# A change to a kernel

A Trainium2 kernel in raw Bass. Each change is traced through the code before it is run; then its result is given, and at the end why.

## The inputs

From the reference program:

~~~python
kernel_name = 'mk_seq_postln_d2_jaxref_r8_8f329f'
~~~

The reference program's inputs, by name, type and shape:

~~~text
L0_attn_x: float32 [2, 1024, 256]
L0_attn_w_qkv: float32 [256, 768]
L0_attn_w_out: float32 [256, 256]
L0_attn_ln_scale: float32 [16]
L0_attn_ln_bias: float32 [16]
L0_ffn_gate_w: float32 [2, 256]
L0_ffn_w_gate: float32 [2, 1024, 256]
L0_ffn_w_up: float32 [2, 1024, 256]
L0_ffn_w_down: float32 [2, 256, 1024]
L1_attn_Wq: float32 [256, 256]
L1_attn_bq: float32 [256]
L1_attn_Wk: float32 [256, 256]
L1_attn_bk: float32 [256]
L1_attn_Wv: float32 [256, 256]
L1_attn_bv: float32 [256]
L1_attn_Wo: float32 [256, 256]
L1_attn_bo: float32 [256]
L1_ffn_gate_w: float32 [256, 32]
L1_ffn_wg: float32 [32, 256, 96]
L1_ffn_wu: float32 [32, 256, 96]
L1_ffn_wd: float32 [32, 96, 256]
L1_ffn_sg: float32 [256, 192]
L1_ffn_su: float32 [256, 192]
L1_ffn_sd: float32 [192, 256]
~~~

## The kernel

This version passes the check below. Parts that the changes do not touch are left out, as marked.

~~~python
from contextlib import ExitStack
import numpy as np
import concourse.bass as bass
from concourse import mybir
F32 = mybir.dt.float32
F32R = mybir.dt.float32r
BF16 = mybir.dt.bfloat16
ALU = mybir.AluOpType
ACT = mybir.ActivationFunctionType
X_AXIS = mybir.AxisListType.X
XY_AXES = mybir.AxisListType.XY
P = 128
BATCH, SEQ, CH = 2, 1024, 256
TILES = SEQ // P
ALL_TILES = BATCH * TILES
KB = CH // P
BANK = 512
QCH = 512
EPS = 1e-5
WEIGHTS_AHEAD = 2
MASKED = -1e30
class Engine:
    def __init__(self, sem, one_by_one=False):
        self.sem, self.count, self.queue = sem, 0, []
        self.one_by_one = one_by_one
    def __call__(self, issue, *waits):
        if self.one_by_one and self.count:
            waits += ((self.sem, self.count),)
        self.count += 1
        self.queue.append((issue, tuple(flat(waits)), True))
        return (self.sem, self.count)
    def quiet(self, issue, *waits):
        self.queue.append((issue, tuple(flat(waits)), False))
    def play(self, eng):
        reached = {}
        for issue, waits, signals in self.queue:
            for sem, value in waits:
                if reached.get(sem, 0) < value:
                    eng.wait_ge(sem, value)
                    reached[sem] = value
            inst = issue(eng)
            if signals:
                inst.then_inc(self.sem, 1)
def flat(waits):
    for w in waits:
        if w is None:
            continue
        if isinstance(w, list):
            yield from flat(w)
        else:
            yield w
class Ring:
    def __init__(self, n):
        self.readers, self.at = [None] * n, 0
    def take(self):
        slot = self.at
        self.at = (self.at + 1) % len(self.readers)
        return slot, self.readers[slot]
    def give(self, slot, *tokens):
        self.readers[slot] = list(tokens)
def copy_on_pool(eng, out, in_):
    return eng.tensor_scalar(out, in_, 1.0, 0.0, ALU.mult, ALU.add)
class AttentionShape:
    def __init__(self, heads, softmax):
        self.heads, self.softmax = heads, softmax
        self.d = CH // heads
        self.rows = 32 if softmax else 64
        self.heads_per_group = P // self.rows
        self.groups = heads // self.heads_per_group
        self.quads = heads // 4
        self.groups_per_quad = 4 // self.heads_per_group
        self.v_row = heads * (self.d + 1) + 32
def build_program(nc, ins, out):
    ctx = ExitStack()
    with ctx:
        def sb(name, shape, dt=F32, stack=ctx):
            return stack.enter_context(nc.sbuf_tensor(name, shape, dt))
        def sem(name):
            return ctx.enter_context(nc.semaphore(name))
        pe, act, dve = (Engine(sem(f"{n}_done")) for n in ("pe", "act", "dve"))
        pool = Engine(sem("pool_done"), one_by_one=True)
        sync = Engine(None)
        def load(name, dst, src, *waits):
            s = sem(f"loaded_{name}")
            sync.quiet(lambda e: e.dma_start(dst, src).then_inc(s, 16), *waits)
            return (s, 16)
        def fence():
            return [(e.sem, e.count) for e in (pe, act, dve, pool)]
        psum = ctx.enter_context(nc.psum_tensor("psum", [P, 8 * BANK], F32))
        pairs = Ring(3)
        o_read = [None, None]
        x = sb("x", [P, ALL_TILES, CH])
        stage = sb("stage", [P, 3072])
        ident = sb("ident", [P, P])
        ident_bf = sb("ident_bf", [P, P], BF16)
        later = sb("later", [P, 2, P])
        later_bf = sb("later_bf", [P, 2, P], BF16)
        ln_stats = sb("ln_stats", [P, ALL_TILES, 6])
        ln_mean_var = sb("ln_mean_var", [P, ALL_TILES, 2])
        ln_sd = sb("ln_sd", [P, ALL_TILES])
        ln_rstd = sb("ln_rstd", [P, ALL_TILES])
        x_dram = ins["x"].rearrange("b (t p) c -> p (b t) c", p=P)
        out_dram = out.rearrange("b (t p) c -> p (b t) c", p=P)
        ident_in = load("ident", ident[:], ins["ident"])
        x_ready = [None] * (ALL_TILES // 4)
        for c in range(ALL_TILES // 4):
            x_ready[c] = load(f"x{c}", x[:, 4 * c:4 * c + 4, :], x_dram[:, 4 * c:4 * c + 4, :])
        later_in = load("later", later[:], ins["later"])
        mask_ready = [dve(lambda e: e.tensor_copy(ident_bf[:], ident[:]), ident_in),
                      dve(lambda e: e.tensor_copy(later_bf[:], later[:]), later_in)]
        def split(src, hi, lo, src_ready, free=None):
            t = pool(lambda e: copy_on_pool(e, hi, src), src_ready, free)
            return pool(lambda e: e.tensor_tensor(lo, src, hi.bitcast(F32), ALU.subtract), t)
        def products(dst, lhs, rhs, last=True, first=True):
            terms = []
            for (lh, ll), (rh, rl) in zip(lhs, rhs):
                terms += [(lh, rh), (lh, rl), (ll, rh)]
            return [(lambda e, a=a, b=b, s=first and i == 0, z=last and i == len(terms) - 1:
                     e.matmul(dst, a, b, start=s, stop=z)) for i, (a, b) in enumerate(terms)]
        def to_channels(src, hi, lo, src_ready, free):
            slot, slot_free = pairs.take()
# ... lines 122 to 135 left out
        def layernorm(c, ready):
# ... lines 137 to 148 left out
            return done[-1]
        def zero(dst, *waits):
            rows, n = dst.shape
            return act(lambda e: e.activation(dst, ident[0:rows, 0:1].to_broadcast([rows, n]), ACT.Copy, scale=0.0),
                       ident_in, *waits)
        stage_free = [None]
        def attention(layer, shape, start):
            s = ExitStack()
            H, d, R = shape.heads, shape.d, shape.rows
            HG = shape.heads_per_group
            def buf(name, sh, dt=F32):
                return sb(f"{name}{layer}", sh, dt, s)
# ... lines 161 to 180 left out
            ROTATING = 6
            def rotated(u, which):
                return probs[:, u // 2, 2 * (u % 2) + which, :]
            def masked_k(slot):
                return km[:, slot] if slot < 2 else xt[:, :].rearrange("p (h n) -> p h n", h=4)
            def pieces(rows, slot):
                return rows[:, slot, :].rearrange("p (t h f) -> p t h f", t=TILES, h=HG)
# ... lines 188 to 196 left out
                             wo_lo[:, :, :].rearrange("p k n -> p (k n)"), wo_in, start)
            stage_free[0] = wo_ready
            v_ones = pool(lambda e: e.memset(v[:], 1.0), start)
            rows_clear = [dve(lambda e: e.memset(q_rows[:].bitcast(F32), 0.0), start),
                          dve(lambda e: e.memset(k_rows[:].bitcast(F32), 0.0), start),
                          [zero(km[:, i, h, :], start) for i in range(2) for h in range(4)]]
            if shape.softmax:
                rows_clear.append(dve(lambda e: e.memset(
                    pieces(k_rows, 0)[:, :, :, 3 * d:3 * d + 2].bitcast(F32), 1.0), rows_clear[1]))
                neg_max = buf("neg_max", [P, 2, TILES, 4])
                flat_ao = ao[0:2].rearrange("p t n -> p (t n)")
                bias, bias_low = flat_ao[:, 0:4 * CH], flat_ao[:, 4 * CH:8 * CH]
                bias_rows = buf("bias_rows", [2, 4 * CH], F32R)
                pick = buf("pick", [2, 2])
                ones_f = buf("ones_f", [2, P])
                ones = buf("ones", [2, P], F32R)
                b_in = [load(f"bias{r}", bias[r:r + 1, :], ins["bias"].rearrange("(a n) -> a n", a=1), start)
                        for r in range(2)]
                b_in.append(load("pick", pick[:], ins["pick"], start))
                b = dve(lambda e: e.tensor_copy(bias_rows[:], bias), b_in)
                b = dve(lambda e: e.tensor_tensor(bias_low, bias, bias_rows[:].bitcast(F32), ALU.subtract), b)
                b = dve(lambda e: e.tensor_scalar(bias_low, bias_low, pick[:, 1:2], None, ALU.mult), b)
                b = dve(lambda e: e.scalar_tensor_tensor(bias_rows[:], bias_rows[:].bitcast(F32), pick[:, 0:1],
                                                         bias_low, ALU.mult, ALU.add), b)
                o = dve(lambda e: e.memset(ones_f[:], 1.0), start)
                bias_ready = [b, dve(lambda e: e.tensor_copy(ones[:], ones_f[:]), o)]
# ... lines 223 to 235 left out
            def x_to_channels(b, c, free):
                cols = slice(c * 512, (c + 1) * 512)
                return to_channels(lambda i: x[:, b * TILES + 4 * c + i, :], xt_hi[:, :, cols], xt_lo[:, :, cols],
                                   x_ready[2 * b + c], free)
            norms_due = []
            for b in range(BATCH):
# ... lines 242 to 246 left out
                def project(t):
                    slot, slot_free = pairs.take()
                    base = slot * 1024
                    cols = slice(t * P, (t + 1) * P)
                    first = True
                    for k in range(KB):
                        for a, w in ((xt_hi, w_hi), (xt_hi, w_lo), (xt_lo, w_hi)):
                            end = k == KB - 1 and a is xt_lo and not shape.softmax
                            pe.quiet(lambda e, a=a, w=w, k=k, f=first, z=end: e.matmul(
                                psum[:, base:base + 512], a[:, k, cols], w[:, k, 0:512], start=f, stop=z),
                                xt_done[t // 4], slot_free, w_ready)
                            mm = (lambda e, a=a, w=w, k=k, f=first, z=end: e.matmul(
                                psum[:, base + 512:base + 768], a[:, k, cols], w[:, k, 512:768], start=f, stop=z))
                            first = False
                            if end:
                                projected = pe(mm)
                            else:
                                pe.quiet(mm)
                    if shape.softmax:
                        pe.quiet(lambda e: e.matmul(psum[:, base:base + 512], ones[:], bias_rows[:, 0:512],
                                                    start=False, stop=True), bias_ready)
                        projected = pe(lambda e: e.matmul(psum[:, base + 512:base + 768], ones[:],
                                                          bias_rows[:, 512:768], start=False, stop=True))
                    vv = v[:, t, 0:H * (d + 1)].rearrange("p (h e) -> p h e", h=H)[:, :, 0:d]
                    v_out = act(lambda e: e.activation(
                        vv, psum[:, base + 512:base + 768].rearrange("p (h e) -> p h e", h=H), ACT.Copy),
                        projected, v_ones, before)
                    v_done.append(v_out)
                    u = t % ROTATING
                    pq = psum[:, base:base + 512].rearrange("p (s h e) -> p s h e", s=2, h=H)
                    ra = rotated(u, 0).rearrange("p (s h e) -> p s h e", s=2, h=H)
                    rb = rotated(u, 1).rearrange("p (s h e) -> p s h e", s=2, h=H)
                    h2 = d // 2
                    def table(tb, lo, hi):
                        return tb[:, t, :, lo:hi].unsqueeze(2).to_broadcast([P, 2, H, hi - lo])
                    free = [before, chain.get(("free", u))]
                    a1 = dve(lambda e: e.tensor_tensor(ra, pq, table(cos, 0, d), ALU.mult),
                             projected, cos_in, free)
                    dve(lambda e: e.tensor_tensor(rb[:, :, :, 0:h2], pq[:, :, :, h2:d], table(sin, 0, h2),
                                                  ALU.mult), sin_in)
                    b2 = dve(lambda e: e.tensor_tensor(rb[:, :, :, h2:d], pq[:, :, :, 0:h2],
                                                       table(sin, h2, d), ALU.mult))
                    pairs.give(slot, v_out, b2)
                    if shape.softmax:
                        done = dve(lambda e: e.tensor_tensor(qk[:, t].rearrange("p s (h e) -> p s h e", h=H),
                                                             ra, rb, ALU.add), b2)
                        qk_done[t] = done
                        chain["free", u] = done
                        return
                    ra2 = rotated(u, 0).rearrange("p (g e) -> p g e", e=d)
                    rb2 = rotated(u, 1).rearrange("p (g e) -> p g e", e=d)
                    m = mom[:, u]
                    r = dve(lambda e: e.tensor_tensor(rotated(u, 0), rotated(u, 0), rotated(u, 1), ALU.add), b2)
                    r = dve(lambda e: e.tensor_reduce(m[:, 0], ra2, X_AXIS, ALU.add), r)
                    r = dve(lambda e: e.tensor_scalar(m[:, 0], m[:, 0], 1.0 / d, None, ALU.mult), r)
                    r = dve(lambda e: e.tensor_tensor(ra2, ra2, m[:, 0].unsqueeze(2).to_broadcast([P, 2 * H, d]),
                                                      ALU.subtract), r)
                    chain["sq", t] = act(lambda e: e.activation(rb2, ra2, ACT.Square), r)
                def spread(t):
                    u = t % ROTATING
                    m = mom[:, u]
                    rb2 = rotated(u, 1).rearrange("p (g e) -> p g e", e=d)
                    r = dve(lambda e: e.tensor_reduce(m[:, 1], rb2, X_AXIS, ALU.add), chain["sq", t])
                    r = dve(lambda e: e.tensor_scalar(m[:, 1], m[:, 1], 1.0 / d, EPS, ALU.mult, ALU.add), r)
                    chain["sd", t] = act(lambda e: e.activation(m[:, 2], m[:, 1], ACT.Sqrt), r)
# ... lines 312 to 326 left out
                group_ready, qt_ready, km_ready = {}, {}, {}
                def cut_pieces(g, t0=0, t1=TILES, hurry=False):
                    for _ in cutting(g, t0, t1, hurry):
                        pass
                def cutting(g, t0=0, t1=TILES, hurry=False):
                    if t0 == 0:
                        group_ready[g] = [*q_taken.take(), None]
                    slot, free = group_ready[g][0:2]
                    hd = slice(g * HG * d, (g + 1) * HG * d)
                    def src(which):
                        return qk[:, t0:t1, which, hd].rearrange("p t (h e) -> p t h e", h=HG)
                    def put(rows, at):
                        return pieces(rows, slot if rows is q_rows else 0)[:, t0:t1, :, at * d:(at + 1) * d]
                    def copy(dst, src, *waits):
                        if hurry:
                            return act(lambda e: e.activation(dst, src, ACT.Copy), *waits)
                        return pool(lambda e: copy_on_pool(e, dst, src), *waits)
                    hi_at = ((0, 1), (0, 2))
                    lo_at = ((2,), (1,)) if shape.softmax else ((2, 3), (1, 3))
                    waits = [qk_done[t0:t1], rows_clear, free, k_read[t0 // 4:t1 // 4]]
                    done = []
                    for which, rows in ((0, q_rows), (1, k_rows)):
                        hi = copy(put(rows, hi_at[which][0]), src(which), waits)
                        low = (dve if hurry else pool)(lambda e, w=which, r=rows: e.tensor_tensor(
                            put(r, lo_at[w][0]), src(w), put(r, hi_at[w][0]).bitcast(F32), ALU.subtract),
                            hi, waits)
                        yield
                        hi = copy(put(rows, hi_at[which][1]), src(which), waits)
                        last = [hi, low]
                        if not shape.softmax:
                            last.append(copy(put(rows, 3), put(rows, lo_at[which][0]).bitcast(F32), low))
                        elif which == 0:
                            last.append((dve if hurry else pool)(lambda e: e.memset(
                                pieces(q_rows, slot)[:, t0:t1, :, 3 * d:3 * d + 2].bitcast(F32), 0.0), waits))
                        done.append(last)
                        if which == 0:
                            yield
                    group_ready[g][2] = done
                def turn_pieces(g, t0=0, t1=TILES):
                    slot, _, done = group_ready[g]
                    cols = slice(t0 * P, t1 * P)
                    def turn(rows, at, ready):
                        pair, pair_free = pairs.take()
                        for t in range(t0, t1):
                            tr = (lambda e, t=t: e.transpose(
                                psum[:, pair * 1024 + (t - t0) * P:pair * 1024 + (t - t0 + 1) * P],
                                rows[:, at, t * P:(t + 1) * P].bitcast(F32), ident[:]))
                            if t == t1 - 1:
                                turned = pe(tr)
                            else:
                                pe.quiet(tr, ready, pair_free)
                        return pair, psum[:, pair * 1024:pair * 1024 + (t1 - t0) * P], turned
                    if t0 == 0:
                        q_slot, q_free = (qt_taken[0] if shape.softmax else qt_taken).take()
                        qt_ready[g] = (q_slot, [q_free])
                    q_slot, q_ready = qt_ready[g]
                    pair, at, turned = turn(q_rows, slot, done[0])
                    q_out = act(lambda e, at=at: e.activation(qt[:, q_slot, cols], at, ACT.Copy),
                                turned, q_ready[0], before)
                    pairs.give(pair, q_out)
                    q_ready.append(q_out)
                    pair, at, turned = turn(k_rows, 0, done[1])
                    for half in range(t0 // 4, t1 // 4):
                        k_read[half] = turned
                    if not shape.softmax and t1 == TILES:
                        q_taken.give(slot, turned)
                    k_out = act(lambda e, at=at: e.activation(kt[:, cols], at, ACT.Copy),
                                turned, kt_read[t0 // 4:t1 // 4], before)
                    pairs.give(pair, k_out)
                    quad, part = divmod(g, shape.groups_per_quad)
                    if part == 0 and t0 == 0:
                        m_slot, m_free = km_taken.take()
                        km_ready[quad] = [m_slot, m_free]
                    m_slot, m_free = km_ready[quad][0:2]
                    for h in range(HG):
                        r = slice(h * R, (h + 1) * R)
                        m_out = pool(lambda e, h=h, r=r: copy_on_pool(
                            e, masked_k(m_slot)[r, part * HG + h, cols], kt[r, cols]), k_out, m_free, rows_clear)
                    km_ready[quad].append(m_out)
                    for half in range(t0 // 4, t1 // 4):
                        kt_read[half] = m_out
                max_done = {}
                def max_units(g):
                    units = []
                    for i in range(TILES):
                        w = (i + 1) * P
                        per = 4 if w <= 256 else 2 if w <= 512 else 1
                        for h0 in range(0, 4, per):
                            units.append((i, w, h0, per))
                    return units
                def max_unit(g, unit):
                    i, w, h0, n = unit
                    slot, slot_free = pairs.take()
                    base = slot * 1024
                    q_slot, q_ready = qt_ready[g]
                    keys = masked_k(km_ready[g][0])
                    waits = [slot_free, q_ready, km_ready[g][2:], mask_ready]
                    q_cols = qt[:, q_slot, i * P:(i + 1) * P]
                    if w <= 256:
                        per, part, stride = 512 // w, w, w
                    elif w <= 512:
                        per, part, stride = 1, w, 512
                    else:
                        per, part, stride = 1, w // 2, 512
                    halves = w // part
                    for h in range(h0, h0 + n, per):
                        for c0 in range(0, w, part):
                            at = base + ((h - h0) * halves + c0 // part) * stride
                            last = c0 + part == w
                            pe.quiet(lambda e, h=h, at=at, c0=c0, z=not last: e.matmul(
                                psum[:, at:at + per * part].rearrange("p (h n) -> p h n", h=per), q_cols,
                                keys[:, h:h + per, c0:c0 + part], start=True, stop=z), waits)
                            if last:
                                dst = psum[:, at:at + per * part].rearrange(
                                    "p (h n) -> p h n", h=per)[:, :, part - P:part]
                                mm = (lambda e, dst=dst: e.matmul(
                                    dst, ident_bf[:], later_bf[:, 0, :].unsqueeze(1).to_broadcast([P, per, P]),
                                    start=False, stop=True))
                                if h == h0 + n - per:
                                    scored = pe(mm)
                                else:
                                    pe.quiet(mm)
                    view = psum[:, base:base + n * halves * stride].rearrange(
                        "p (h s n) -> p h s n", h=n, s=halves)[:, :, :, 0:part]
                    m = dve(lambda e: e.tensor_reduce(neg_max[:, g % 2, i, h0:h0 + n], view, XY_AXES, ALU.max,
                                                      negate=True), scored, max_done.get(("read", g - 2)), before)
                    pairs.give(slot, m)
                    max_done[g, i] = m
                    if i == TILES - 1 and h0 == 3:
                        qt_taken[0].give(q_slot, scored)
                def cut_max(g, half):
                    slot = group_ready[g][0]
                    t0, t1 = half * 4, half * 4 + 4
                    nm = neg_max[:, g % 2, t0:t1, :].unsqueeze(3)
                    at = pieces(q_rows, slot)[:, t0:t1, :, 3 * d:3 * d + 1]
                    at_lo = pieces(q_rows, slot)[:, t0:t1, :, 3 * d + 1:3 * d + 2]
                    m = pool(lambda e: copy_on_pool(e, at, nm), max_done[g, t1 - 1])
                    m = pool(lambda e: e.tensor_tensor(at_lo, nm, at.bitcast(F32), ALU.subtract), m)
                    if half:
                        max_done["read", g] = m
                    max_done["cut", g, half] = m
                def turn_max(g, half):
                    slot, m = group_ready[g][0], max_done["cut", g, half]
                    t0, t1 = half * 4, half * 4 + 4
                    pair, pair_free = pairs.take()
                    for t in range(t0, t1):
                        tr = (lambda e, t=t: e.transpose(
                            psum[:, pair * 1024 + (t - t0) * P:pair * 1024 + (t - t0 + 1) * P],
                            q_rows[:, slot, t * P:(t + 1) * P].bitcast(F32), ident[:]))
                        if t == t1 - 1:
                            turned = pe(tr)
                        else:
                            pe.quiet(tr, m, pair_free)
                    if half:
                        q_taken.give(slot, turned)
                    if half == 0:
                        q_slot, q_free = qt_taken[1].take()
                        qt_ready["max", g] = [q_slot, q_free]
                    q_slot, q_free = qt_ready["max", g][0:2]
                    q_out = act(lambda e: e.activation(qt[:, 2 + q_slot, half * 512:(half + 1) * 512],
                                                       psum[:, pair * 1024:pair * 1024 + 512], ACT.Copy),
                                turned, q_free, before)
                    pairs.give(pair, q_out)
                    qt_ready["max", g].append(q_out)
                weighed = []
                o_turn = {}
                def weigh(step):
                    quad, c, key, q0, w, slot, ready = step
                    bank = (6 + c) * BANK
                    bank_free = o_read[c] if key == 0 else None
                    for h in range(4):
                        at = (4 * quad + h) * (d + 1)
                        mm = (lambda e, h=h, at=at: e.matmul(
                            psum[32 * h:32 * h + 32, bank + q0:bank + QCH], v[:, key, at:at + 32],
                            probs[:, slot, h, 0:w], start=(key == 0), stop=(key == 4 * c + 3)))
                        if h == 3:
                            done = pe(mm)
                        else:
                            pe.quiet(mm, ready, bank_free, v_done)
                    p_taken.give(slot, done)
                    if key == 4 * c + 3:
                        if c == 0:
                            o_turn[quad] = list(oc_taken.take())
                        oc, oc_free = o_turn[quad][0:2]
                        o_out = act(lambda e: e.activation(o_cols[:, oc, c * QCH:(c + 1) * QCH],
                                                           psum[:, bank:bank + QCH], ACT.Copy), done, oc_free)
                        o_turn[quad].append(o_out)
                        o_read[c] = o_out
                def weights_step(quad, c, key):
                    j = key - 4 * c
                    q0 = max(j, 0) * P
                    w = QCH - q0
                    per = 2 if w > 256 else 4
                    keys = masked_k(km_ready[quad][0])
                    masks = j >= 0 and shape.softmax
                    p_slot, p_free = p_taken.take()
                    ready = []
                    for h0 in range(0, 4, per):
                        slot, slot_free = pairs.take()
                        base = slot * 1024
                        early = max(0, 256 - w)
                        stride = 512 if per == 2 else w + early
                        for h in range(h0, h0 + per):
                            if shape.softmax:
                                q_slot, q_ready = 2 + qt_ready["max", quad][0], qt_ready["max", quad][2 + c]
                            else:
                                q_slot, q_ready = qt_ready[2 * quad + h // 2]
                            at = base + (h - h0) * stride
                            mm = (lambda e, h=h, at=at, q_slot=q_slot: e.matmul(
                                psum[:, at:at + early + w], keys[:, h, key * P:(key + 1) * P],
                                qt[:, q_slot, c * QCH + q0 - early:(c + 1) * QCH], start=True, stop=not masks))
                            if masks:
                                pe.quiet(mm, slot_free, q_ready, km_ready[quad][2:])
                                mm = (lambda e, at=at: e.matmul(psum[:, at + early:at + early + P], ident_bf[:], later_bf[:, 1, :],
                                                                start=False, stop=True))
                            if h == h0 + per - 1:
                                scored = pe(mm, q_ready)
                            else:
                                pe.quiet(mm, slot_free, q_ready, km_ready[quad][2:])
                        view = psum[:, base:base + per * stride].rearrange("p (h n) -> p h n", h=per)[
                            :, :, early:early + w]
                        dst = probs[:, p_slot, h0:h0 + per, 0:w]
                        t = act(lambda e, view=view, dst=dst: e.activation(
                            dst, view, ACT.Exp if shape.softmax else ACT.Square), scored, p_free, qk_done)
                        pairs.give(slot, t)
                        if not shape.softmax:
                            where = pool if (key + h0 // 2) % 4 == 3 and j < 0 else dve
                            t = where(lambda e, dst=dst: e.tensor_tensor(dst, dst, dst, ALU.mult), t)
                        ready.append(t)
                    if j >= 0 and not shape.softmax:
                        dst = probs[:, p_slot, :, 0:P]
                        ready.append(pool(lambda e: e.affine_select(
                            out=dst, in_=dst, compare_op=ALU.is_ge, fill=0.0, base=0,
                            pattern=[[0, 4], [1, P]], channel_multiplier=-1), ready[:]))
                    if key == 4 * c + 3 and c == 1:
                        km_taken.give(km_ready[quad][0], scored)
                        if shape.softmax:
                            qt_taken[1].give(qt_ready["max", quad][0], scored)
                        else:
                            for g in (2 * quad, 2 * quad + 1):
                                qt_taken.give(qt_ready[g][0], scored)
                    weighed.append((quad, c, key, q0, w, p_slot, ready))
                    if len(weighed) > WEIGHTS_AHEAD:
                        weigh(weighed.pop(0))
                def normalize(quad, t0=0, t1=TILES):
                    while weighed and weighed[0][0] == quad and weighed[0][1] * 4 < t1:
                        weigh(weighed.pop(0))
                    oc = o_turn[quad][0]
                    pair, pair_free = pairs.take()
                    for t in range(t0, t1):
# ... lines 577 to 581 left out
                        else:
                            pe.quiet(tr, o_turn[quad][2:], pair_free)
                    if t1 == TILES:
                        oc_taken.give(oc, turned)
                    o = psum[:, pair * 1024:pair * 1024 + (t1 - t0) * P].rearrange("p (t h e) -> p t h e", t=t1 - t0, h=4)
                    rcp = o_rcp[:, quad % 2, t0:t1].unsqueeze(3)
                    r = dve(lambda e: e.reciprocal(rcp, o[:, :, :, d:d + 1]), turned, before)
                    dst = ao[:, t0:t1, quad * 4 * d:(quad + 1) * 4 * d].rearrange("p t (h e) -> p t h e", h=4)
                    done = dve(lambda e: e.tensor_tensor(
                        dst, o[:, :, :, 0:d], rcp.to_broadcast([P, t1 - t0, 4, d]), ALU.mult), r)
# ... lines 592 to 594 left out
                def turn_out(c, ready):
                    cols = slice(c * 512, (c + 1) * 512)
                    turned_out[c] = to_channels(lambda i: ao[:, 4 * c + i, :], xt_hi[:, :, cols], xt_lo[:, :, cols],
                                                ready, (pe.sem, pe.count))
                def project_out(c):
                    slot, slot_free = pairs.take()
                    base = slot * 1024
                    for i in range(4):
                        dst = psum[:, base + i * CH:base + (i + 1) * CH]
                        tk = slice((4 * c + i) * P, (4 * c + i + 1) * P)
                        todo = products(dst, [(xt_hi[:, k, tk], xt_lo[:, k, tk]) for k in range(KB)],
                                        [(wo_hi[:, k, :], wo_lo[:, k, :]) for k in range(KB)],
                                        last=not shape.softmax)
                        if shape.softmax:
                            todo.append(lambda e, dst=dst: e.matmul(dst, ones[:], bias_rows[:, 3 * CH:4 * CH],
                                                                    start=False, stop=True))
                        for mm in todo[:-1]:
                            pe.quiet(mm, turned_out[c], slot_free, wo_ready)
                        projected = pe(todo[-1])
                    g = 2 * b + c
                    xs = x[:, 4 * g:4 * g + 4, :].rearrange("p t n -> p (t n)")
                    added = dve(lambda e: e.tensor_tensor(xs, psum[:, base:base + 1024], xs, ALU.add),
                                projected, x_ready[g])
                    pairs.give(slot, added)
                    x_ready[g] = added
                    norms_due.append(g)
                HALF = TILES // 2
                def first_max(i0, i1):
                    for unit in max_units(0):
                        if i0 <= unit[0] < i1:
                            max_unit(0, unit)
                for t in range(TILES + 2):
                    if t < TILES:
                        project(t)
                    if not shape.softmax:
                        if 1 <= t <= TILES:
                            spread(t - 1)
                        if 2 <= t:
                            scale(t - 2)
                    if not shape.softmax and t == HALF + 3:
                        for g in (0, 1):
                            cut_pieces(g, 0, HALF, hurry=True)
                            turn_pieces(g, 0, HALF)
                    if shape.softmax and t == HALF + 1:
                        cut_pieces(0, 0, HALF, hurry=True)
                        turn_pieces(0, 0, HALF)
                    if shape.softmax and HALF + 1 < t < TILES:
                        first_max(2 * (t - HALF - 2), 2 * (t - HALF - 1))
                projected_all = (pe.sem, pe.count)
                while norms_due:
                    g = norms_due.pop()
# ... lines 646 to 655 left out
                else:
                    for g in (0, 1):
                        cut_pieces(g, HALF, TILES, hurry=True)
                        turn_pieces(g, HALF, TILES)
                for quad in range(shape.quads):
                    steps = [(c, key) for c in range(SEQ // QCH) for key in range(4 * c + 4)]
                    between = []
                    if quad:
                        between.append((3, lambda q=quad - 1: normalize(q)))
                    if shape.softmax:
                        between.append((0, lambda q=quad: cut_max(q, 1)))
                        between.append((2, lambda q=quad: turn_max(q, 1)))
                        if quad + 2 < shape.quads:
                            between.append((4, lambda q=quad + 2: cut_pieces(q)))
                            between.append((9, lambda q=quad + 2: turn_pieces(q)))
                        if quad + 1 < shape.quads:
                            units = max_units(quad + 1)
                            for n, unit in enumerate(units):
                                between.append((0.5 + n * 11.5 / len(units),
                                                lambda q=quad + 1, unit=unit: max_unit(q, unit)))
                            between.append((7, lambda q=quad + 1: cut_max(q, 0)))
                            between.append((10, lambda q=quad + 1: turn_max(q, 0)))
                    elif quad + 1 < shape.quads:
                        for g, at in ((2 * quad + 2, 0), (2 * quad + 3, 4)):
                            parts = cutting(g)
                            for n in range(4):
                                between.append((at + n, lambda parts=parts: next(parts, None)))
                            between.append((at + 4.5, lambda g=g: turn_pieces(g)))
                    if quad == shape.quads - 1:
# ... lines 685 to 688 left out
                    for n, (c, key) in enumerate(steps):
                        while between and between[0][0] <= n:
                            between.pop(0)[1]()
                        weights_step(quad, c, key)
# ... lines 693 to 708 left out
        def experts(layer, start, groups, n_experts):
            s = ExitStack()
            def buf(name, sh, dt=F32):
                return sb(f"{name}{layer}", sh, dt, s)
            T = BATCH * SEQ
# ... lines 714 to 724 left out
            E = n_experts
# ... lines 726 to 729 left out
            def weight_work(n):
# ... lines 731 to 733 left out
                def bring():
# ... lines 735 to 744 left out
                    for dst, src in srcs.values():
                        w_loads[1] += 16
                        sync.quiet(lambda e, dst=dst, src=src: e.dma_start(dst, src).then_inc(w_loads[0], 16),
                                   stage_free[0])
                    box["in"] = (w_loads[0], w_loads[1])
                work = [bring]
                for i, name in enumerate(("gate", "up", "down")):
                    rows = width if name == "down" else P
                    n_cols = tiles * CH if name == "down" else KB * cols
                    def cut(which, i=i, name=name, rows=rows, n_cols=n_cols):
                        src = stage[0:rows, i * 1024:i * 1024 + n_cols]
                        hi, lo = (p[0:rows, box["slot"], 0:n_cols] for p in parts[name])
                        if which == 0:
                            box["t"] = pool(lambda e: copy_on_pool(e, hi, src), box["in"], box["free"], start)
                        else:
                            box["t"] = pool(lambda e: e.tensor_tensor(lo, src, hi.bitcast(F32), ALU.subtract),
                                            box["t"])
                            w_state[n, name] = (box["slot"], box["t"])
                            if name == "down":
                                stage_free[0] = box["t"]
# ... lines 765 to 776 left out
            ROUTER_BANKS = (2 * BANK, 5 * BANK)
# ... lines 778 to 822 left out
            else:
                TOP_K = 6
# ... lines 825 to 831 left out
                F = groups[0][0]
# ... lines 833 to 882 left out
            OUT = 6 * BANK
# ... lines 884 to 935 left out
                        def weights(name, k):
                            at = k * width * tiles + j * width
                            return tuple(p[:, w_slot, at:at + width] for p in parts[name])
# ... lines 939 to 989 left out
        def _(eng):
            sync.play(eng)
            eng.wait_ge(stored, 16 * (ALL_TILES // 4))
        block.tensor(pe.play)
        block.scalar(act.play)
        block.vector(dve.play)
        block.gpsimd(pool.play)
def rope_tables(base_freqs, angles, scale):
    c = np.cos(angles.astype(np.float64))
    s = np.sin(angles.astype(np.float64))
    cos = np.concatenate([c, c], -1)
    sin = np.concatenate([-s, s], -1)
    both = [np.stack([t * scale, t], 1).astype(np.float32) for t in (cos, sin)]
    return [np.ascontiguousarray(t.reshape(TILES, P, 2, -1).transpose(1, 0, 2, 3)) for t in both]
def constants(n_experts, expert_width):
    f32 = np.float32
    d0, d1 = CH // 16, CH // 32
    t = np.arange(SEQ, dtype=f32)
    inv0 = (1.0 / f32(10000.0) ** (np.arange(0, d0, 2, dtype=f32) / f32(d0))).astype(f32)
    cos0, sin0 = rope_tables(inv0, t[:, None] * inv0[None, :], 1.0)
    theta = (f32(10000.0) ** (-np.arange(0, d1, 2, dtype=f32) / f32(d1))).astype(f32)
    temporal = np.floor((np.arange(SEQ) // 72).astype(f32) * 0.5).astype(f32)
    angles = (t[:, None] * theta).astype(np.float64) + (temporal[:, None] * theta).astype(np.float64)
    cos1, sin1 = rope_tables(theta, angles, 1.0 / np.sqrt(d1))
    i = np.arange(P)
    return {
        "ident": np.eye(P, dtype=f32),
        "later": np.stack([np.where(i[None, :] > i[:, None], f32(MASKED), f32(0)),
                           np.where(i[None, :] < i[:, None], f32(MASKED), f32(0))], 1),
        "pick": np.eye(2, dtype=f32),
        "pick_f": np.tile(np.repeat(np.eye(n_experts, dtype=f32), expert_width, axis=1), (2, 1)),
        "cos0": cos0, "sin0": sin0, "cos1": cos1, "sin1": sin1,
    }
def kernel(**inputs):
    import concourse.bacc as bacc
    from concourse.bass_utils import run_bass_kernel_spmd
    a = {k: np.asarray(v) for k, v in inputs.items()}
    width = a["L1_ffn_wd"].shape[0] * a["L1_ffn_wd"].shape[1]
    def by_channel(w):
        return w.transpose(1, 0, 2).reshape(CH, -1)
    arrays = {
# ... lines 1031 to 1036 left out
        "down0": a["L0_ffn_w_down"].transpose(0, 2, 1).reshape(-1, CH),
        "wqkv1": np.concatenate([a["L1_attn_Wq"].T, a["L1_attn_Wk"].T, a["L1_attn_Wv"].T], 1),
        "wo1": a["L1_attn_Wo"].T,
        "bias": np.concatenate([a["L1_attn_bq"], a["L1_attn_bk"], a["L1_attn_bv"], a["L1_attn_bo"]]),
# ... lines 1041 to 1048 left out
    for name, value in arrays.items():
        value = np.ascontiguousarray(value)
        feeds[f"in_{name}"] = value
        ins[name] = nc.dram_tensor(f"in_{name}", value.shape, mybir.dt.from_np(value.dtype),
                                   kind="ExternalInput").ap()
    out = nc.dram_tensor("out", (BATCH, SEQ, CH), F32, kind="ExternalOutput").ap()
# ... lines 1055 to 1058 left out
~~~

## The check

Each version is built for the chip and then run in the instruction-level simulator with its race detector on. The run must end, and the outputs must be finite and agree with the reference within bounds. A version can fail by a data race, a semaphore race, a deadlock, NaN or inf, wrong values, a read of memory that it has not written, or a refusal by the build. The simulator fills memory that was never written with NaN and refuses most reads of bytes that still belong to an earlier tile. The race detector takes semaphore waits and drains, with what follows from them, as order. Queue order serves between TensorE's matmuls and transposes, except in the row-tile case below; on another engine it does not order a compute instruction's write after an earlier compute instruction's read, whatever the distance. It also counts as data races, when nothing orders them, two engines on one PSUM bank and 32-partition quadrant, reads included; two matmuls from different row tiles of one tiling mode into one bank and quadrant; and two Pool instructions in which different Q7 cores both read or both write the same 16 partitions, the cores being counted from each operand's start partition. A wait on an engine's compute instruction covers its earlier compute instructions. Most reads of SBUF or PSUM bytes last written under another tensor's name are refused, padding included.

## Change 1, to the kernel above

~~~diff
--- before.py
+++ after.py
@@ -31,6 +31,12 @@
         return (self.sem, self.count)
     def quiet(self, issue, *waits):
         self.queue.append((issue, tuple(flat(waits)), False))
+    def mark_last(self):
+        issue, waits, signals = self.queue[-1]
+        if not signals:
+            self.count += 1
+            self.queue[-1] = (issue, waits, True)
+        return self.count
     def play(self, eng):
         reached = {}
         for issue, waits, signals in self.queue:
@@ -93,8 +99,8 @@
         stage = sb("stage", [P, 3072])
         ident = sb("ident", [P, P])
         ident_bf = sb("ident_bf", [P, P], BF16)
-        later = sb("later", [P, 2, P])
-        later_bf = sb("later_bf", [P, 2, P], BF16)
+        later = sb("later", [P, P])
+        later_bf = sb("later_bf", [P, P], BF16)
         ln_stats = sb("ln_stats", [P, ALL_TILES, 6])
         ln_mean_var = sb("ln_mean_var", [P, ALL_TILES, 2])
         ln_sd = sb("ln_sd", [P, ALL_TILES])
@@ -203,7 +209,8 @@
             if shape.softmax:
                 rows_clear.append(dve(lambda e: e.memset(
                     pieces(k_rows, 0)[:, :, :, 3 * d:3 * d + 2].bitcast(F32), 1.0), rows_clear[1]))
-                neg_max = buf("neg_max", [P, 2, TILES, 4])
+                neg_max = buf("neg_max", [P, 2, 2, TILES, 4])
+                no_keys_before = dve(lambda e: e.memset(neg_max[:, :, 1, 0, :], -MASKED), start)
                 flat_ao = ao[0:2].rearrange("p t n -> p (t n)")
                 bias, bias_low = flat_ao[:, 0:4 * CH], flat_ao[:, 4 * CH:8 * CH]
                 bias_rows = buf("bias_rows", [2, 4 * CH], F32R)
@@ -406,65 +413,66 @@
                     for half in range(t0 // 4, t1 // 4):
                         kt_read[half] = m_out
                 max_done = {}
-                def max_units(g):
+                def max_units(t0=0, t1=TILES):
                     units = []
-                    for i in range(TILES):
-                        w = (i + 1) * P
+                    for i in range(t0, t1):
+                        if i % 2 == 0:
+                            units.append((i, None, None))
+                        w = i * P
                         per = 4 if w <= 256 else 2 if w <= 512 else 1
-                        for h0 in range(0, 4, per):
-                            units.append((i, w, h0, per))
+                        units += [(i, h0, per) for h0 in range(0, 4, per) if w]
                     return units
                 def max_unit(g, unit):
-                    i, w, h0, n = unit
+                    i, h0, n = unit
                     slot, slot_free = pairs.take()
                     base = slot * 1024
                     q_slot, q_ready = qt_ready[g]
                     keys = masked_k(km_ready[g][0])
-                    waits = [slot_free, q_ready, km_ready[g][2:], mask_ready]
-                    q_cols = qt[:, q_slot, i * P:(i + 1) * P]
-                    if w <= 256:
-                        per, part, stride = 512 // w, w, w
-                    elif w <= 512:
-                        per, part, stride = 1, w, 512
+                    waits = [slot_free, q_ready, km_ready[g][2:], mask_ready, max_done.get(("cut", g - 2))]
+                    def score(tile, at, heads, k0, k1, masked=False):
+                        dst = psum[:, at:at + (k1 - k0) * len(heads)].rearrange("p (h n) -> p h n", h=len(heads))
+                        pe.quiet(lambda e: e.matmul(dst, qt[:, q_slot, tile * P:(tile + 1) * P],
+                                                    keys[:, heads[0]:heads[-1] + 1, k0:k1],
+                                                    start=True, stop=not masked), waits)
+                    if h0 is None:
+                        for u in range(2):
+                            tile, at = i + u, base + u * 512
+                            score(tile, at, range(4), tile * P, (tile + 1) * P, masked=True)
+                            scored = pe(lambda e, at=at: e.matmul(
+                                psum[:, at:at + 512].rearrange("p (h n) -> p h n", h=4), ident_bf[:],
+                                later_bf[:].unsqueeze(1).to_broadcast([P, 4, P]), start=False, stop=True))
+                        view = psum[:, base:base + 1024].rearrange("p (t h n) -> p t h n", t=2, h=4)
+                        m = dve(lambda e: e.tensor_reduce(neg_max[:, g % 2, 0, i:i + 2, :], view, X_AXIS, ALU.max,
+                                                          negate=True), scored, before)
                     else:
-                        per, part, stride = 1, w // 2, 512
-                    halves = w // part
-                    for h in range(h0, h0 + n, per):
-                        for c0 in range(0, w, part):
-                            at = base + ((h - h0) * halves + c0 // part) * stride
-                            last = c0 + part == w
-                            pe.quiet(lambda e, h=h, at=at, c0=c0, z=not last: e.matmul(
-                                psum[:, at:at + per * part].rearrange("p (h n) -> p h n", h=per), q_cols,
-                                keys[:, h:h + per, c0:c0 + part], start=True, stop=z), waits)
-                            if last:
-                                dst = psum[:, at:at + per * part].rearrange(
-                                    "p (h n) -> p h n", h=per)[:, :, part - P:part]
-                                mm = (lambda e, dst=dst: e.matmul(
-                                    dst, ident_bf[:], later_bf[:, 0, :].unsqueeze(1).to_broadcast([P, per, P]),
-                                    start=False, stop=True))
-                                if h == h0 + n - per:
-                                    scored = pe(mm)
-                                else:
-                                    pe.quiet(mm)
-                    view = psum[:, base:base + n * halves * stride].rearrange(
-                        "p (h s n) -> p h s n", h=n, s=halves)[:, :, :, 0:part]
-                    m = dve(lambda e: e.tensor_reduce(neg_max[:, g % 2, i, h0:h0 + n], view, XY_AXES, ALU.max,
-                                                      negate=True), scored, max_done.get(("read", g - 2)), before)
+                        w = i * P
+                        per, part, stride = (512 // w, w, w) if w <= 256 else (1, w, 512) if w <= 512 else (1, w // 2, 512)
+                        halves = w // part
+                        for h in range(h0, h0 + n, per):
+                            for k0 in range(0, w, part):
+                                score(i, base + ((h - h0) * halves + k0 // part) * stride, range(h, h + per),
+                                      k0, k0 + part)
+                        scored = (pe.sem, pe.mark_last())
+                        view = psum[:, base:base + n * halves * stride].rearrange(
+                            "p (h s n) -> p h s n", h=n, s=halves)[:, :, :, 0:part]
+                        m = dve(lambda e: e.tensor_reduce(neg_max[:, g % 2, 1, i, h0:h0 + n], view, XY_AXES, ALU.max,
+                                                          negate=True), scored, before)
                     pairs.give(slot, m)
-                    max_done[g, i] = m
                     if i == TILES - 1 and h0 == 3:
                         qt_taken[0].give(q_slot, scored)
+                    max_done[g] = m
                 def cut_max(g, half):
                     slot = group_ready[g][0]
                     t0, t1 = half * 4, half * 4 + 4
-                    nm = neg_max[:, g % 2, t0:t1, :].unsqueeze(3)
+                    nm = neg_max[:, g % 2, 0, t0:t1, :]
+                    m = dve(lambda e: e.tensor_tensor(nm, nm, neg_max[:, g % 2, 1, t0:t1, :], ALU.min),
+                            max_done[g], no_keys_before)
+                    nm = nm.unsqueeze(3)
                     at = pieces(q_rows, slot)[:, t0:t1, :, 3 * d:3 * d + 1]
                     at_lo = pieces(q_rows, slot)[:, t0:t1, :, 3 * d + 1:3 * d + 2]
-                    m = pool(lambda e: copy_on_pool(e, at, nm), max_done[g, t1 - 1])
+                    m = pool(lambda e: copy_on_pool(e, at, nm), m)
                     m = pool(lambda e: e.tensor_tensor(at_lo, nm, at.bitcast(F32), ALU.subtract), m)
-                    if half:
-                        max_done["read", g] = m
-                    max_done["cut", g, half] = m
+                    max_done["cut", g] = max_done["cut", g, half] = m
                 def turn_max(g, half):
                     slot, m = group_ready[g][0], max_done["cut", g, half]
                     t0, t1 = half * 4, half * 4 + 4
@@ -518,7 +526,6 @@
                     w = QCH - q0
                     per = 2 if w > 256 else 4
                     keys = masked_k(km_ready[quad][0])
-                    masks = j >= 0 and shape.softmax
                     p_slot, p_free = p_taken.take()
                     ready = []
                     for h0 in range(0, 4, per):
@@ -534,11 +541,7 @@
                             at = base + (h - h0) * stride
                             mm = (lambda e, h=h, at=at, q_slot=q_slot: e.matmul(
                                 psum[:, at:at + early + w], keys[:, h, key * P:(key + 1) * P],
-                                qt[:, q_slot, c * QCH + q0 - early:(c + 1) * QCH], start=True, stop=not masks))
-                            if masks:
-                                pe.quiet(mm, slot_free, q_ready, km_ready[quad][2:])
-                                mm = (lambda e, at=at: e.matmul(psum[:, at + early:at + early + P], ident_bf[:], later_bf[:, 1, :],
-                                                                start=False, stop=True))
+                                qt[:, q_slot, c * QCH + q0 - early:(c + 1) * QCH], start=True, stop=True))
                             if h == h0 + per - 1:
                                 scored = pe(mm, q_ready)
                             else:
@@ -553,7 +556,7 @@
                             where = pool if (key + h0 // 2) % 4 == 3 and j < 0 else dve
                             t = where(lambda e, dst=dst: e.tensor_tensor(dst, dst, dst, ALU.mult), t)
                         ready.append(t)
-                    if j >= 0 and not shape.softmax:
+                    if j >= 0:
                         dst = probs[:, p_slot, :, 0:P]
                         ready.append(pool(lambda e: e.affine_select(
                             out=dst, in_=dst, compare_op=ALU.is_ge, fill=0.0, base=0,
@@ -620,9 +623,8 @@
                     norms_due.append(g)
                 HALF = TILES // 2
                 def first_max(i0, i1):
-                    for unit in max_units(0):
-                        if i0 <= unit[0] < i1:
-                            max_unit(0, unit)
+                    for unit in max_units(i0, i1):
+                        max_unit(0, unit)
                 for t in range(TILES + 2):
                     if t < TILES:
                         project(t)
@@ -669,7 +671,7 @@
                             between.append((4, lambda q=quad + 2: cut_pieces(q)))
                             between.append((9, lambda q=quad + 2: turn_pieces(q)))
                         if quad + 1 < shape.quads:
-                            units = max_units(quad + 1)
+                            units = max_units()
                             for n, unit in enumerate(units):
                                 between.append((0.5 + n * 11.5 / len(units),
                                                 lambda q=quad + 1, unit=unit: max_unit(q, unit)))
@@ -1014,8 +1016,7 @@
     i = np.arange(P)
     return {
         "ident": np.eye(P, dtype=f32),
-        "later": np.stack([np.where(i[None, :] > i[:, None], f32(MASKED), f32(0)),
-                           np.where(i[None, :] < i[:, None], f32(MASKED), f32(0))], 1),
+        "later": np.where(i[None, :] > i[:, None], f32(MASKED), f32(0)),
         "pick": np.eye(2, dtype=f32),
         "pick_f": np.tile(np.repeat(np.eye(n_experts, dtype=f32), expert_width, axis=1), (2, 1)),
         "cos0": cos0, "sin0": sin0, "cos1": cos1, "sin1": sin1,
~~~

### Trace

1. The diff, hunk by hunk.
 - `mark_last` turns the last queued entry into a signalling one and raises `count`.
 - `later`/`later_bf` become [P, P], and the host constant "later" becomes one 128x128 table.
 - `neg_max` becomes [P, 2, 2, TILES, 4], with a memset of `neg_max[:, :, 1, 0, :]` to 1e30.
 - `max_units`/`max_unit` split the diagonal blocks (row 0 of the new axis) from the earlier keys (row 1).
 - `cut_max` gains a DVE `ALU.min`, and `max_done` gets the keys `g` and `("cut", g)`.
 - `weights_step` drops the mask matmul, and the Pool `affine_select` now also serves softmax.
 - `first_max` and the `between` list use the new unit lists.

2. `mark_last`. The queue tail after the loop is a `score` entry, whose lambda returns `e.matmul(...)`, so `then_inc` has an instruction. From count N the entry becomes non-quiet and the token is N+1. No later PE entry has been queued yet, so increments follow queue order. Matmuls complete in program order by the Trainium skill's TensorE page, so the token covers the other matmuls of the unit.

3. Space. `neg_max` grows from 256 to 512 bytes per partition. `later` falls by 512 bytes and `later_bf` by 256, though the allocation lifetimes differ. The growth is small and needs no sum.

4. Units. i=0 gives a diagonal unit only. i=1 gives (1,0,4). i=2 gives a diagonal and (2,0,4). i=3 gives two of two heads. i=4 gives a diagonal and two. i=5 gives four. i=6 gives a diagonal and four. i=7 gives four. The total is 1+1+2+2+3+4+5+4 = 22. The old list had 1+1+2+2+16 = 22, so the positions 0.5 + n*11.5/22 are the same. Tiles 0 to 3 take n=0..5, the last at 3.11, before `cut_max(.., 0)` at 7. The last unit is at 11.48, above step 11. The code after that loop is left out, but the old list also put its last unit there.

5. PSUM layout. In a diagonal unit u=0 writes base..base+512 and u=1 the next bank. Each bank gets one `start=True` matmul of 4*128 columns and then the identity matmul with `start=False` over the same 512 columns, so it accumulates. For w=128: one matmul of 512 columns. For w=256: per=2, at base and base+512. For w=384 and 512: one head per bank. For w=640: parts of 320 in two banks. For w=896: parts of 448. No bank receives two starting groups, and no output crosses a bank. The views cover 512, 1024, and n*halves*512 columns cut to `part`, all written. The reduce view of the diagonal, [P,2,4,128], matches the output [P,2,4].

6. Do the lambdas in `score` capture moving names? `tile`, `heads`, `k0`, `k1`, `masked` and `dst` are locals of each call, and the identity lambda binds `at=at`. The capture is sound.

7. First quad. `first_max` runs at t=6 with (0,2) and at t=7 with (2,4). The diagonal unit at 0 reads tiles 0 and 1, and that at 2 reads tiles 2 and 3; all were turned at t=5. `km_ready[g][2:]` and `q_ready` carry those tokens. The call for the other tiles is left out.

8. `neg_max` writers and reuse. Row 1 of tile 0 has only the memset as writer, and `cut_max` waits on `no_keys_before`. The other cells are written by reductions, and `max_done[g]` is the latest DVE token, which covers the earlier ones. Can a reduction for g overwrite what `cut_max(g-2)` still reads? The direct DVE wait is gone, but PE waits on `("cut", g-2)`, the second Pool instruction of the half issued last, and DVE waits on `scored`. That chain also orders the DVE min of g-2. Half 1 of g-2 is queued at step 0 of quad g-2, before units of g begin in quad g-1. For a new batch `max_done` is empty and the reduction still carries `before`, whose definition is left out.

9. `cut_max` numbers. The reductions hold negated maxima, so the min of the two is the negated overall maximum; tile 0 takes min(value, 1e30) = value. Half 0 touches tiles 0..3 only, while later reductions write tiles 4..7.

10. Late binding in `cut_max`. The lambda `e.tensor_tensor(nm, nm, neg_max[:, g % 2, 1, t0:t1, :], ALU.min)` runs in `play`, after `nm = nm.unsqueeze(3)`. Its first two operands are then [P,4,4,1] and the third [P,4,4]. Does this alter addresses? The added dimension has size 1, both patterns walk 16 consecutive elements per partition, and the order agrees, so the values are right. Whether the builder demands identical shapes is not settled by the printed lines, and the Trainium skill does not say. This remains the open risk of a refusal.

11. WAR on `q_rows`. Pool writes the maximum columns after the DVE min, which follows reductions that follow PE scores queued after the transposes of the same pieces. The removed wait on `max_done[g, t1 - 1]` is replaced by a later or equal token.

12. Removed mask in `weights_step`. The waits `slot_free`, `q_ready` and `km_ready` sat on the first masked matmul. For h below the last head the remaining quiet matmul carries them, and per is 2 or 4, so the last head follows it. The score group now closes with `stop=True`.

13. `affine_select` for softmax. For j=1, q0=128 and w=384, and columns 0:128 of `probs` are the diagonal block. The condition column - partition >= 0 keeps query >= key. It waits on `ready[:]`, both Exp tokens for w>256, and its own token joins `ready`, on which `weigh` waits. `probs` is SBUF, legal for Pool. Unmasked future scores now pass through Exp. Overflow would need a future score about 88 above the causal maximum; the select fills such cells with 0, and normalised activations make the gap improbable.

14. Ring release. `qt_taken[0].give` fires at i=7, h0=3, the final unit, and its token covers every earlier PE read. PE waits on Pool work queued earlier, whose own dependencies lie earlier still, so no cycle forms.

15. Weighing. No race, hang or wrong index follows from the printed lines. The riskiest new access is the DVE min in `cut_max`. Its ordering is closed by `max_done[g], no_keys_before`, and its address pattern by the unit size of the extra dimension. A refusal over the mismatched rank is the leading possible failure, ahead of an Exp overflow. The forecast is a pass with that reservation.

Verdict before the run: it passes the check (chance of passing: 64 in 100).

### Result

The version produced NaN or inf.

~~~text
NonfiniteError: dt.float32@psum_set+2048:[[4096, 128], [1, 1024]]_acted has 1 nonfinite elements, 0.000762939453125%
~~~

## Trying a fix

Step 13 names this overflow but calls it improbable. `psum`+2048 is slot 2; its 1024 columns fit w=512 or 256, and 0.000762939453125% of 128×1024 is one element, made infinite by Exp. The select comes too late; dropping the mask requires an earlier cap, leaving causal scores and change 1 intact.

~~~diff
--- before.py
+++ after.py
@@ -549,7 +549,11 @@
                         view = psum[:, base:base + per * stride].rearrange("p (h n) -> p h n", h=per)[
                             :, :, early:early + w]
+                        ready_scores = scored
+                        if j >= 0 and shape.softmax:
+                            ready_scores = dve(lambda e, s=view[:, :, 0:P]: e.tensor_scalar(
+                                s, s, 8.0, None, ALU.min), scored)
                         dst = probs[:, p_slot, h0:h0 + per, 0:w]
                         t = act(lambda e, view=view, dst=dst: e.activation(
-                            dst, view, ACT.Exp if shape.softmax else ACT.Square), scored, p_free, qk_done)
+                            dst, view, ACT.Exp if shape.softmax else ACT.Square), ready_scores, p_free, qk_done)
                         pairs.give(slot, t)
                         if not shape.softmax:
~~~

The diagonal scores are capped at 8 before Exp, so future cells stay finite until the select zeroes them. Causal scores, already less their maximum, lie near or below zero and pass unchanged. DVE waits for PE, Exp for DVE, and the slot is released by Exp, so no bank is shared. No memory is added. The remaining risks are in-place PSUM writing and a race or wrong value that the early stop hid. Chance of passing: 84 in 100.

The patched version passed the check.

The pass confirms that capping the diagonal scores before Exp cures the fault; the patched version was not run on a chip. Change 1 stays whole, with the split maxima and the select. The patch adds a DVE pass over the diagonal blocks, for which Exp now waits. The bound of 8.0 was not varied. The printed code shows no other place to mend: layer 0 uses `ACT.Square`, and `max_unit` still masks its diagonal.

## Why change 1 failed

The deciding rule is the check's: as the message shows, it refuses a nonfinite result of an activation, even if a later instruction would discard it. Before change 1, the `later_bf[:, 1, :]` matmul added `MASKED` to later keys ahead of `ACT.Exp`.

Whether a chip suffers was not tried. A true select would replace the inf with 0.0 before `weigh` reads it; in that case the cap changes no output and only satisfies the check.

The trace in hindsight. Step 13 reached the right place and closed it wrongly: "normalised activations make the gap improbable". Nothing was checked for that. In `project` the softmax branch returns after the rotation, before the mean and spread work of the other branch. Its q and k are therefore not normalised per head, and they carry a bias. For query 0 the maximum is taken over one key, so no bound on the gap follows from the code.

Step 13 also relied on the select that "fills such cells with 0", which comes after Exp.

Step 15 ranked the refusal feared in step 10 above the overflow. The patched version keeps the `ALU.min` line with the late-bound `nm` and passes, so the build accepts the mismatched rank and the values agree. The counts in steps 3 and 4 hold: 22 units before and after. Step 12 is right about the waits around the removed matmul; its numerical job is the question that step 13 closed wrongly.

To carry over. When a causal mask moves from before an Exp to after it, and the subtracted maximum covers only allowed keys, ask what bounds the masked scores; without a bound, an inf can appear at the Exp, and this check refuses it even if a later select would discard it.
